# A change to a kernel

A Trainium2 kernel in Tile. Each change is traced through the code before it is run; then its result is given, and at the end why.

## The inputs

The reference program's inputs, by name, type and shape:

~~~text
x: float32 [16, 64, 64, 128]
L0_conv_wf0: float32 [128, 128]
L0_conv_uf0: float32 [128, 128]
L0_conv_bf0: float32 [128]
L0_conv_wf1: float32 [128, 128]
L0_conv_uf1: float32 [128, 128]
L0_conv_bf1: float32 [128]
L0_conv_wi: float32 [128, 128]
L0_conv_ui: float32 [128, 128]
L0_conv_bi: float32 [128]
L0_conv_wo: float32 [128, 128]
L0_conv_uo: float32 [128, 128]
L0_conv_bo: float32 [128]
L0_conv_wc: float32 [128, 128]
L0_conv_uc: float32 [128, 128]
L0_conv_bc: float32 [128]
L1_attn_gamma: float32 [128]
L1_attn_beta: float32 [128]
L1_attn_w_qkv: float32 [128, 384]
L1_attn_w_out: float32 [128, 128]
L1_attn_b_out: float32 [128]
L1_attn_conv_w: float32 [8, 1, 33, 1]
L1_ffn_W: float32 [128, 128]
L1_ffn_V: float32 [128, 128]
L1_ffn_gamma: float32 [128]
L1_ffn_beta: float32 [128]
~~~

## The kernel

This version passes the check below. Parts that the changes do not touch are left out, as marked.

~~~python
from contextlib import ExitStack
import concourse.bass as bass
import concourse.tile as tile
from concourse import bass_isa, mybir
from concourse.masks import make_identity
from concourse._compat import with_exitstack
F32 = mybir.dt.float32
AF = mybir.ActivationFunctionType
ALU = mybir.AluOpType
AX = mybir.AxisListType
PSUM = bass.MemoryType.PSUM
DRAM = bass.MemoryType.DRAM
P = 128
# ... lines 14 to 19 left out
def group_stats(nc, tc, x, ident, mhalf, gmean, grstd):
    B, D0, D1, F = x.shape
    N = D0 * D1
    K = N // P
    GS = 4
    with ExitStack() as ctx:
        cp = ctx.enter_context(tc.tile_pool(name="gs_c", bufs=1))
        ld = ctx.enter_context(tc.tile_pool(name="gs_ld", bufs=3))
        sp = ctx.enter_context(tc.tile_pool(name="gs_s", bufs=2))
# ... lines 29 to 37 left out
        mv = cp.tile([P, B, 2], F32, name="gs_mv")
# ... lines 39 to 41 left out
            st = sp.tile([P, K // 4, 6], F32, tag="st", name="gs_st")
# ... lines 43 to 59 left out
        var = cp.tile([P, B], F32, name="gs_var")
        nc.vector.tensor_copy(var, vg)
        inv_std(nc, cp, grstd, var, mhalf, "gs")
def lstm_grid(nc, tc, x, w, u, bias, ident, mhalf, gmean, grstd, t1, acc):
    B, D0, D1, F = x.shape
    C = 32
    T = P // B
    xv = x.rearrange("b i j f -> (i j) b f")
    tv = t1.rearrange("b n f -> n b f")
    with ExitStack() as ctx:
        cp = ctx.enter_context(tc.tile_pool(name="ls_c", bufs=1))
        ld = ctx.enter_context(tc.tile_pool(name="ls_ld", bufs=6))
        wk = ctx.enter_context(tc.tile_pool(name="ls_wk", bufs=3))
        sm = ctx.enter_context(tc.tile_pool(name="ls_sm", bufs=4))
        ps_z = ctx.enter_context(tc.tile_pool(name="ls_psz", bufs=5, space=PSUM))
        ps_t = ctx.enter_context(tc.tile_pool(name="ls_pst", bufs=1, space=PSUM))
# ... lines 76 to 90 left out
        for d in range(D0 + D1 - 1):
            lo, hi = max(0, d - D1 + 1), min(d, D0 - 1) + 1
            hp, hn = hs[(d + 1) % 2], hs[d % 2]
            cpv, cn = cs[(d + 1) % 2], cs[d % 2]
            for i0 in range(lo, hi, C):
                n = min(C, hi - i0)
                ncol = n * B
                tiles = [(k, i0 + k * T, min(T, hi - i0 - k * T)) for k in range(-(-n // T))]
                xt = ld.tile([P, 4, F], F32, tag="xt", name="ls_xt")
# ... lines 100 to 102 left out
                xp = ps_t.tile([P, 4 * P], F32, tag="xp", name="ls_xp")
# ... lines 104 to 106 left out
                nc.vector.tensor_tensor(
                    xn[:, :n], xp[:, :ncol].rearrange("p (c b) -> p c b", b=B),
                    gmean[:, None, :].to_broadcast([P, n, B]), ALU.subtract,
                )
                nc.gpsimd.tensor_tensor(xn[:, :n], xn[:, :n], grstd[:, None, :].to_broadcast([P, n, B]), ALU.mult)
# ... lines 112 to 118 left out
                hsum = wk.tile([P, C * B], F32, tag="hsum", name="ls_hsum")
                nc.vector.tensor_add(hsum[:, :ncol], hu, hl)
                gates = []
                for g, hin in enumerate((hu, hl, hsum[:, :ncol], hsum[:, :ncol], hsum[:, :ncol])):
                    z = ps_z.tile([P, C * B], F32, tag="z", name="ls_z")
                    nc.tensor.matmul(z[:, :ncol], wt[g], xr, start=True, stop=False)
                    nc.tensor.matmul(z[:, :ncol], ut[g], hin, start=False, stop=True)
                    a = wk.tile([P, C * B], F32, tag=f"g{g}", name=f"ls_g{g}")
                    nc.scalar.activation(a[:, :ncol], z[:, :ncol], AF.Tanh if g == 4 else AF.Sigmoid, bias=bt[g])
                    gates.append(a[:, :ncol])
                f0, f1, it, ot, cand = gates
                nc.vector.tensor_mul(f0, f0, cu)
                nc.gpsimd.tensor_mul(f1, f1, cl)
                nc.vector.tensor_mul(it, it, cand)
                nc.vector.tensor_add(f0, f0, f1)
                nc.vector.tensor_add(co, f0, it)
                nc.scalar.activation(cand, co, AF.Tanh)
                nc.vector.tensor_mul(ho, ot, cand)
# ... lines 137 to 166 stand in the diff
def double_inv_std(nc, pool, r1, r2, v2, var, mhalf, tag):
    inv_std(nc, pool, r1, var, mhalf, tag + "a")
    nc.gpsimd.tensor_mul(v2, r1, r1)
    nc.gpsimd.tensor_mul(v2, v2, var)
    inv_std(nc, pool, r2, v2, mhalf, tag + "b")
def column(nc, pool, vec, name):
    a = pool.tile([P, 1], F32, name=name)
    nc.sync.dma_start(out=a, in_=vec.rearrange("(p o) -> p o", o=1))
    return a
def head_mask(nc, pool, heads):
    mask = pool.tile([P, heads], F32, name="head_mask")
    nc.gpsimd.memset(mask, 1.0)
    dh = P // heads
    for base, sign in ((0, 1), (dh - 1, -1)):
        nc.gpsimd.affine_select(
            out=mask, in_=mask, compare_op=ALU.is_ge, fill=0.0, base=base,
            pattern=[[-dh * sign, heads]], channel_multiplier=sign,
        )
    return mask
def by_head(nc, pool, src, mask, name):
    heads, m = mask.shape[1], src.shape[1]
    a = pool.tile([P, heads, m], F32, tag=name, name=name)
    nc.gpsimd.tensor_tensor(
        a, src[:, None, :].to_broadcast([P, heads, m]), mask[:, :, None].to_broadcast([P, heads, m]), ALU.mult
    )
    return a
def landmarks(nc, tc, acc, gamma, beta, wqkv, mask, ident, ql, kl, pinvT):
    B, M = ql.shape[1:]
    H = mask.shape[1]
    NP = H // 2
    W = NP * P
    ITERS = 6
    GROUP = 4
    with ExitStack() as ctx:
        cp = ctx.enter_context(tc.tile_pool(name="lm_c", bufs=1))
        wk = ctx.enter_context(tc.tile_pool(name="lm_wk", bufs=GROUP))
        ps = ctx.enter_context(tc.tile_pool(name="lm_ps", bufs=8, space=PSUM))
        def bank():
            return ps.tile([P, NP, P], F32, tag="bank", name="lm_bank")
        gm = cp.tile([P, 1], F32, name="lm_gm")
        nc.vector.tensor_scalar(gm, gamma, 1.0 / M, None, ALU.mult)
        xl = cp.tile([P, M, B], F32, name="lm_xl")
        nc.vector.tensor_scalar(xl, acc, gm, beta, ALU.mult, ALU.add)
        step = 512 // B
        for w, (dst, scale) in enumerate(((ql, 0.25), (kl, 1.0))):
            for i in range(0, M, step):
                p = ps.tile([P, step, B], F32, tag="bank", name="lm_bank")
                nc.tensor.matmul(p, wqkv[:, w * P : (w + 1) * P], xl[:, i : i + step, :], start=True, stop=True)
                nc.scalar.activation(dst[:, :, i : i + step].rearrange("p b i -> p i b"), p, AF.Copy, scale=scale)
        eyes = []
        for v in (7.0, 15.0, 13.0):
            e = cp.tile([P, NP, P], F32, name=f"lm_eye{int(v)}")
            nc.vector.tensor_scalar(e, ident[:, None, :].to_broadcast([P, NP, P]), v, None, ALU.mult)
            eyes.append(e)
        X = cp.tile([P, B, NP, P], F32, name="lm_x")
# ... lines 222 to 224 left out
        for b in range(B):
            qm = by_head(nc, wk, ql[:, b, :], mask, "lm_qm")
            s = ps.tile([P, NP, M], F32, tag="bank", name="lm_bank")
# ... lines 228 to 246 left out
        top = cp.tile([P, 2], F32, name="lm_top")
# ... lines 248 to 264 left out
        for b0 in range(0, B, GROUP):
            bs = range(b0, min(b0 + GROUP, B))
            z, zT = {}, {}
            for b in bs:
                z[b] = wk.tile([P, NP, P], F32, tag="z", name="lm_z")
                zT[b] = wk.tile([P, NP, P], F32, tag="zT", name="lm_zT")
                nc.vector.tensor_scalar(z[b], XT[:, b], z_scale, None, ALU.mult)
                nc.vector.tensor_scalar(zT[b], X[:, b], z_scale, None, ALU.mult)
            for it in range(ITERS):
                a, xzT = {}, {}
                for b in bs:
                    a[b] = eye_minus(0, products(XT[:, b], z[b]), "a")
                    t = products(z[b], XT[:, b])
                    xzT[b] = wk.tile([P, NP, P], F32, tag="xzT", name="lm_xzT")
                    nc.scalar.copy(xzT[b], t)
                for b in bs:
                    a[b] = eye_minus(1, products(xzT[b], a[b]), "b")
                for b in bs:
                    a[b] = eye_minus(2, products(xzT[b], a[b]), "a")
                for b in bs:
                    pT = products(a[b], zT[b])
                    if it + 1 < ITERS:
                        p = products(zT[b], a[b])
                        z[b] = wk.tile([P, NP, P], F32, tag="z", name="lm_z")
                        nc.scalar.mul(z[b], p, 0.25)
                        zT[b] = wk.tile([P, NP, P], F32, tag="zT", name="lm_zT")
                        nc.scalar.mul(zT[b], pT, 0.25)
                    else:
                        zT[b] = wk.tile([P, NP, P], F32, tag="zT", name="lm_zT")
# ... lines 294 to 301 stand in the diff
        ps = ctx.enter_context(tc.tile_pool(name="cb_ps", bufs=2, space=PSUM))
        flat = dram.tile([P * (row + 1)], F32, name="cb_flat")
        zero = sp.tile([P, row + 1], F32, name="cb_zero")
        nc.vector.memset(zero, 0.0)
        nc.sync.dma_start(out=flat.rearrange("(m c) -> m c", m=P), in_=zero)
        first = P - KS // 2
        nc.sync.dma_start(
            out=flat.rearrange("(m c) -> m c", m=P)[:, :row].rearrange("m (h c) -> m h c", h=H)[:, :, first : first + KS],
            in_=conv_w.rearrange("h a k c -> (a c) h k").to_broadcast([P, H, KS]),
        )
        tm = sp.tile([P, H, 3, P], F32, name="cb_tm")
        nc.sync.dma_start(out=tm.rearrange("m h s p -> m (h s p)"), in_=flat[: P * row].rearrange("(m c) -> m c", m=P))
        for h in range(H):
            t = ps.tile([P, 3, P], F32, tag="t", name="cb_t")
            for s in range(3):
                nc.tensor.transpose(t[:, s, :], tm[:, h, s, :], ident)
            nc.vector.tensor_copy(bands[:, h], t[:, 1, :])
# ... lines 319 to 583 stand in the diff
    L = N // CH
    S = 8
    NB = L // S
    GI = 2
    FLIGHT = 4
    WARM = 12
    AGREE = 2.0 ** -18
    NG = B // GI
    W = GI * CH
    with ExitStack() as ctx:
        cp = ctx.enter_context(tc.tile_pool(name="rc_c", bufs=1))
        vT = cp.tile([P, P], F32, name="rc_vT")
        scale = cp.tile([P, 1], F32, name="rc_scale")
        shift = cp.tile([P, 1], F32, name="rc_shift")
        res = cp.tile([P, NG], F32, name="rc_res")
        with ExitStack() as fast:
            lx = fast.enter_context(tc.tile_pool(name="rc_lx", bufs=3))
            wsp = fast.enter_context(tc.tile_pool(name="rc_wsp", bufs=FLIGHT * NB))
            tp = fast.enter_context(tc.tile_pool(name="rc_tp", bufs=4))
            st = fast.enter_context(tc.tile_pool(name="rc_st", bufs=FLIGHT))
            ps_z = fast.enter_context(tc.tile_pool(name="rc_psz", bufs=4, space=PSUM))
            ps_t = fast.enter_context(tc.tile_pool(name="rc_pst", bufs=4, space=PSUM))
            v = cp.tile([P, P], F32, name="rc_v")
            nc.sync.dma_start(out=v, in_=ffn_v)
            vp = ps_t.tile([P, 4, P], F32, tag="t", name="rc_t")
            nc.tensor.transpose(vp[:, 0, :], v, ident)
            nc.vector.tensor_copy(vT, vp[:, 0, :])
            mv = cp.tile([P, 2], F32, name="rc_mv")
            nc.vector.bn_aggr(mv, wx_stats.rearrange("p c s -> p (c s)"))
# ... lines 613 to 616 left out
            class Group:
                pass
            def begin(g):
                gr = Group()
# ... lines 621 to 624 left out
                half = N // 2
                for i in range(GI):
                    for h in range(2):
# ... lines 628 to 631 left out
                        for k in reversed(range(NB)):
                            src = w[:, :, k * S : (k + 1) * S].rearrange("p c s -> p s c")
# ... lines 634 to 638 left out
                gr.a = st.tile([P, GI, CH], F32, tag="a", name="rc_a")
                gr.b = st.tile([P, GI, CH], F32, tag="b", name="rc_b")
                gr.y0 = st.tile([P, GI, CH], F32, tag="y0", name="rc_y0")
# ... lines 642 to 660 left out
            def step(gr, s):
                y = gr.ws[s // S][:, s % S]
                nc.vector.tensor_add(y, product(gr), y)
                nc.scalar.activation(y, y, AF.Sigmoid)
                gr.last = y
# ... lines 666 to 668 left out
                tt = tp.tile([P, GI, S, H], F32, tag="tt", name="rc_tt")
# ... lines 670 to 702 left out
def in_order(nc, tc, wx, t2, vT, scale, shift, ident, out):
    B, H, N = wx.shape
    SB = 512 // B
    with ExitStack() as ctx:
        cp = ctx.enter_context(tc.tile_pool(name="io_c", bufs=1))
        ld = ctx.enter_context(tc.tile_pool(name="io_ld", bufs=1))
        wk = ctx.enter_context(tc.tile_pool(name="io_wk", bufs=1))
        ps_z = ctx.enter_context(tc.tile_pool(name="io_psz", bufs=4, space=PSUM))
        ps_t = ctx.enter_context(tc.tile_pool(name="io_pst", bufs=2, space=PSUM))
        state = cp.tile([P, B], F32, name="io_state")
        nc.vector.memset(state, 0.0)
        with tc.For_i(0, N, P) as n0:
            wt = ld.tile([P, B, P], F32, tag="wt", name="io_wt")
            nc.gpsimd.dma_start(out=wt, in_=wx[:, :, bass.ds(n0, P)].rearrange("b h t -> h b t"))
            tt = ld.tile([P, B, H], F32, tag="tt", name="io_tt")
# ... lines 718 to 721 left out
            last = state
            for s in range(0, P, SB):
                z = ps_z.tile([P, SB, B], F32, tag="z", name="io_z")
                nc.tensor.matmul(z, ident, ws[:, s : s + SB, :], start=True, stop=True)
                for t in range(SB):
                    nc.tensor.matmul(z[:, t, :], vT, last, start=False, stop=True, skip_group_check=True)
                    last = ys[:, s + t, :]
                    nc.scalar.activation(last, z[:, t, :], AF.Sigmoid)
            nc.vector.tensor_copy(state, last)
            for b in range(0, B, 4):
                yp = ps_t.tile([P, 4, P], F32, tag="t", name="io_t")
                for k in range(4):
                    nc.tensor.transpose(yp[:, k, :], ys[:, :, b + k], ident)
                nc.vector.tensor_add(tt[:, b : b + 4, :], yp, tt[:, b : b + 4, :])
            nc.gpsimd.dma_start(out=out[:, bass.ds(n0, P), :].rearrange("b t f -> t b f"), in_=tt)
GATES = ("f0", "f1", "i", "o", "c")
_INS = (
    ["x"]
    + [f"L0_conv_{k}{g}" for g in GATES for k in "wub"]
    + [f"L1_attn_{k}" for k in ("gamma", "beta", "w_qkv", "w_out", "b_out", "conv_w")]
    + [f"L1_ffn_{k}" for k in ("W", "V", "gamma", "beta")]
# ... lines 743 to 745 left out
def kernel_body(ctx: ExitStack, tc: tile.TileContext, ins: dict, out: bass.AP):
    nc = tc.nc
    x = ins["x"]
    B, D0, D1, F = x.shape
    N = D0 * D1
    HEADS = ins["L1_attn_conv_w"].shape[0]
    const = ctx.enter_context(tc.tile_pool(name="const", bufs=1))
    dram = ctx.enter_context(tc.tile_pool(name="scratch", bufs=1, space=DRAM))
    ident = const.tile([P, P], F32, name="ident")
    make_identity(nc, ident)
    mhalf = const.tile([P, 32], F32, name="mhalf")
    nc.gpsimd.memset(mhalf, -0.5)
    mask = head_mask(nc, const, HEADS)
    wqkv = const.tile([P, 3 * P], F32, name="wqkv")
    nc.sync.dma_start(out=wqkv, in_=ins["L1_attn_w_qkv"])
# ... lines 761 to 767 stand in the diff
    wx_stats = const.tile([P, B * N // 512, 6], F32, name="wx_stats")
    with tc.tile_pool(name="lmk", bufs=1) as lmk:
        ql = lmk.tile([P, B, D0], F32, name="ql")
        kl = lmk.tile([P, B, D0], F32, name="kl")
        with tc.tile_pool(name="first", bufs=1) as first:
            acc = first.tile([P, D0, B], F32, name="acc")
            gmean = first.tile([P, B], F32, name="gmean")
            grstd = first.tile([P, B], F32, name="grstd")
            group_stats(nc, tc, x, ident, mhalf, gmean, grstd)
            lw = [[ins[f"L0_conv_{k}{g}"] for g in GATES] for k in "wub"]
            lstm_grid(nc, tc, x, *lw, ident, mhalf, gmean, grstd, t1, acc)
            landmarks(nc, tc, acc, gamma, beta, wqkv, mask, ident, ql, kl, pinvT)
        attention(
            nc, tc, t1, gamma, beta, wqkv, ins["L1_attn_w_out"], ins["L1_attn_b_out"], ins["L1_attn_conv_w"],
            ins["L1_ffn_W"], mask, ident, mhalf, dram, ql, kl, pinvT, t2, wx, wx_stats,
        )
    recurrence(
        nc, tc, wx, wx_stats, t2, ins["L1_ffn_V"], fgamma, fbeta, ident, mhalf, out.rearrange("b i j f -> b (i j) f")
# ... lines 786 to 798 left out
        for i, (shape, dtype) in enumerate(_OUTS)
# ... lines 800 to 804 left out
~~~

## The check

Each version is built for the chip and then run in the instruction-level simulator with its race detector on. The run must end, and the outputs must be finite and agree with the reference within bounds. A version can fail by a data race, a semaphore race, a deadlock, NaN or inf, wrong values, a read of memory that it has not written, or a refusal by the build. The simulator fills memory that was never written with NaN and refuses most reads of bytes that still belong to an earlier tile. Tile gives a tile its slot at its first write; tiles of one tag take their slots in the order in which the code first writes them, while other ready work may be reordered; a deadlock over slots is found when the kernel is built.

## Change 1, to the kernel above

~~~diff
--- before.py
+++ after.py
@@ -137,30 +137,29 @@
                 hq = ps_t.tile([P, 4, P], F32, tag="hq", name="ls_hq")
                 for k, i, c in tiles:
                     nc.tensor.transpose(hq[: c * B, k, :], ho[:, k * P : k * P + c * B], ident)
-                tt = wk.tile([P, 4, F], F32, tag="tt", name="ls_tt")
-                mv = sm.tile([P, 4, 2], F32, tag="mv", name="ls_mv")
+                tt = wk.tile([P, 4, F + 4], F32, tag="tt", name="ls_tt")
                 for k, i, c in tiles:
                     q = c * B
-                    nc.vector.tensor_add(tt[:q, k, :], hq[:q, k, :], xt[:q, k, :])
-                    s = d + (D1 - 1) * i
-                    nc.sync.dma_start(out=tv[s : s + (D1 - 1) * (c - 1) + 1 : D1 - 1], in_=tt[:q, k, :])
+                    nc.vector.tensor_add(tt[:q, k, 0:F], hq[:q, k, :], xt[:q, k, :])
                     st = sm.tile([P, 6], F32, tag="st", name="ls_st")
-                    nc.vector.bn_stats(st[:q], tt[:q, k, :])
-                    nc.vector.bn_aggr(mv[:q, k, :], st[:q])
+                    nc.vector.bn_stats(st[:q], tt[:q, k, 0:F])
+                    nc.vector.bn_aggr(tt[:q, k, F : F + 2], st[:q])
                 full = [t for t in tiles if t[2] == T]
                 parts = [(P, 0, len(full))] if full else []
                 parts += [(c * B, k, k + 1) for k, i, c in tiles if c < T]
-                r1 = sm.tile([P, 4], F32, tag="r1", name="ls_r1")
                 r2 = sm.tile([P, 4], F32, tag="r2", name="ls_r2")
                 v2 = sm.tile([P, 4], F32, tag="v2", name="ls_v2")
                 for q, k0, k1 in parts:
-                    double_inv_std(nc, sm, r1[:q, k0:k1], r2[:q, k0:k1], v2[:q, k0:k1], mv[:q, k0:k1, 1], mhalf, "ls")
-                    nc.gpsimd.tensor_mul(r2[:q, k0:k1], r2[:q, k0:k1], r1[:q, k0:k1])
+                    var, r1, r12 = (tt[:q, k0:k1, F + j] for j in (1, 2, 3))
+                    double_inv_std(nc, sm, r1, r2[:q, k0:k1], v2[:q, k0:k1], var, mhalf, "ls")
+                    nc.gpsimd.tensor_mul(r12, r2[:q, k0:k1], r1)
                 yq = ps_t.tile([P, 4 * P], F32, tag="yq", name="ls_yq")
                 for k, i, c in tiles:
                     q = c * B
                     y = wk.tile([P, F], F32, tag="y", name="ls_y")
-                    nc.vector.tensor_scalar(y[:q], tt[:q, k, :], mv[:q, k, 0:1], r2[:q, k : k + 1], ALU.subtract, ALU.mult)
+                    nc.vector.tensor_scalar(y[:q], tt[:q, k, 0:F], tt[:q, k, F : F + 1], tt[:q, k, F + 3 :], ALU.subtract, ALU.mult)
+                    s = d + (D1 - 1) * i
+                    nc.sync.dma_start(out=tv[s : s + (D1 - 1) * (c - 1) + 1 : D1 - 1], in_=tt[:q, k, :])
                     nc.tensor.transpose(yq[:, k * P : k * P + q], y[:q], ident[:q, :q])
                 ar = acc[:, i0 : i0 + n].rearrange("p c b -> p (c b)")
                 nc.vector.tensor_add(ar, ar, yq[:, :ncol])
@@ -294,8 +293,8 @@
                         nc.scalar.mul(zT[b], pT, 0.25)
                         nc.sync.dma_start(out=pinvT[b], in_=zT[b].rearrange("p n m -> p (n m)"))
 def conv_bands(nc, tc, conv_w, dram, ident, bands, edges):
+    H, _, KS, _ = conv_w.shape
     E = edges.shape[2]
-    H, _, KS, _ = conv_w.shape
     row = H * 3 * P
     with ExitStack() as ctx:
         sp = ctx.enter_context(tc.tile_pool(name="cb_s", bufs=1))
@@ -319,265 +318,395 @@
             nc.vector.tensor_copy(edges[P - E :, h], t[P - E :, 0, 0:E])
             nc.vector.tensor_copy(edges[0:E, h], t[0:E, 2, P - E :])
 def attention(nc, tc, t1, gamma, beta, wqkv, w_out, b_out, conv_w, ffn_w, mask, ident, mhalf, dram, ql, kl, pinvT, t2, wx, wx_stats):
-    B, N, F = t1.shape
+    B, N, FW = t1.shape
+    F = P
     H = mask.shape[1]
     M = kl.shape[2]
     DH = F // H
     K = N // P
-    Q = K // 4
+    C = 4
+    Q = K // C
     NP = H // 2
-    W = NP // 2 * P
-    W2 = 2 * DH
-    E = 32
+    E = W2 = 2 * DH
+    GC = C * P
+    BF = mybir.dt.bfloat16
     with ExitStack() as ctx:
         cp = ctx.enter_context(tc.tile_pool(name="at_c", bufs=1))
         bands = cp.tile([P, H, P], F32, name="bands")
         edges = cp.tile([P, H, E], F32, name="edges")
         conv_bands(nc, tc, conv_w, dram, ident, bands, edges)
-        big = ctx.enter_context(tc.tile_pool(name="at_big", bufs=2))
-        one = ctx.enter_context(tc.tile_pool(name="at_one", bufs=1))
+        big = ctx.enter_context(tc.tile_pool(name="at_big", bufs=2 * Q))
         wk = ctx.enter_context(tc.tile_pool(name="at_wk", bufs=2))
         sm = ctx.enter_context(tc.tile_pool(name="at_sm", bufs=3))
-        ps_m = ctx.enter_context(tc.tile_pool(name="at_psm", bufs=4, space=PSUM))
-        ps_t = ctx.enter_context(tc.tile_pool(name="at_pst", bufs=2, space=PSUM))
+        ps_q = ctx.enter_context(tc.tile_pool(name="at_psq", bufs=2, space=PSUM))
+        ps_s = ctx.enter_context(tc.tile_pool(name="at_pss", bufs=3, space=PSUM))
         ps_a = ctx.enter_context(tc.tile_pool(name="at_psa", bufs=1, space=PSUM))
-        def mm(shape):
-            return ps_m.tile(shape, F32, tag="mm", name="at_mm")
-        def tr():
-            return ps_t.tile([P, 4, P], F32, tag="tr", name="at_tr")
+        def quad():
+            return [ps_q.tile([P, 2, GC], F32, tag="quad", name="at_quad") for _ in range(2)]
+        def bank(shape):
+            return ps_s.tile(shape, F32, tag="bank", name="at_bank")
         wo = cp.tile([P, F], F32, name="at_wo")
         nc.sync.dma_start(out=wo, in_=w_out)
         bo = cp.tile([P, F], F32, name="at_bo")
         nc.sync.dma_start(out=bo, in_=b_out.rearrange("(o f) -> o f", o=1).to_broadcast([P, F]))
         wf = cp.tile([P, P], F32, name="at_wf")
         nc.sync.dma_start(out=wf, in_=ffn_w)
-        t = tr()
+        t = bank([P, C, P])
         nc.tensor.transpose(t[:, 0, :], wf, ident)
         wfT = cp.tile([P, P], F32, name="at_wfT")
         nc.vector.tensor_copy(wfT, t[:, 0, :])
         ones = cp.tile([P, P], F32, name="at_ones")
         nc.vector.memset(ones, 1.0)
+        ones_b = cp.tile([P, P], BF, name="at_onesb")
+        nc.vector.memset(ones_b, 1.0)
+        nth = cp.tile([P, 3], F32, name="at_nth")
+        nc.vector.tensor_reduce(nth, ident.rearrange("p (n s) -> p s n", n=NP)[:, 0:3, :], AX.X, ALU.add)
+        minus = cp.tile([P, 2, M], F32, name="at_minus")
+        nc.vector.tensor_scalar(minus, nth[:, 0:2, None].to_broadcast([P, 2, M]), -1.0, None, ALU.mult)
+        heads = cp.tile([P, 2, DH], F32, name="at_heads")
+        nc.vector.memset(heads, 0.0)
+        for j in range(2):
+            nc.vector.memset(heads[j * M : (j + 1) * M, j, :], 1.0)
         V = cp.tile([P, K, F], F32, name="at_v")
-        ga, av = [], []
+        R = cp.tile([P, K, H, DH], F32, name="at_R")
+        tops, avs = [], []
         for k in range(2):
-            a = cp.tile([P, NP, 2, DH + 1], F32, name=f"at_ga{k}")
+            a = cp.tile([P, C, P], F32, name=f"at_top{k}")
             nc.vector.memset(a, 0.0)
-            for j in range(2):
-                nc.vector.memset(a[j * M : (j + 1) * M, :, j, DH : DH + 1], 1.0)
-            ga.append(a)
+            tops.append(a)
             a = cp.tile([P, NP, 2, DH], F32, name=f"at_av{k}")
             nc.vector.memset(a, 0.0)
-            av.append(a)
+            avs.append(a)
+        def quarter(n):
+            return slice(n * W2, (n + 1) * W2)
         class Image:
+            pass
+        class Group:
             pass
         def prepare(b):
             im = Image()
             im.b = b
             im.qm = by_head(nc, wk, ql[:, b, :], mask, "at_qm").rearrange("p h m -> p (h m)")
             im.km = by_head(nc, wk, kl[:, b, :], mask, "at_km").rearrange("p h m -> p (h m)")
-            im.PB = wk.tile([P, NP, P], F32, tag="pb", name="at_pb")
+            im.PB = wk.tile([P, NP, P], F32, tag="pb", name="at_pb", bufs=1)
             nc.sync.dma_start(out=im.PB.rearrange("p n m -> p (n m)"), in_=pinvT[b])
-            im.T = big.tile([P, K, F], F32, tag="T", name="at_T")
-            nc.sync.dma_start(out=im.T, in_=t1[b].rearrange("(k p) f -> p k f", p=P))
-            im.mv = sm.tile([P, K, 2], F32, tag="mv", name="at_mv")
-            for k in range(K):
-                st = sm.tile([P, 6], F32, tag="st", name="at_st")
-                nc.vector.bn_stats(st, im.T[:, k, :])
-                nc.vector.bn_aggr(im.mv[:, k, :], st)
-            im.r1 = sm.tile([P, K], F32, tag="r1", name="at_r1")
-            im.r2 = sm.tile([P, K], F32, tag="r2", name="at_r2")
-            v2 = sm.tile([P, K], F32, tag="v2", name="at_v2")
-            double_inv_std(nc, sm, im.r1, im.r2, v2, im.mv[:, :, 1], mhalf, "at")
-            im.QT = big.tile([P, N], F32, tag="QT", name="at_QT")
-            im.KT = one.tile([P, N], F32, tag="KT", name="at_KT")
-            im.mxq = sm.tile([P, NP, Q], F32, tag="mxq", name="at_mxq")
+            im.mxq = sm.tile([P, NP, Q], F32, tag="mxq", name="at_mxq", bufs=2)
+            im.groups = []
             return im
-        def project(im, q):
-            T = im.T
-            cols = slice(q * 4 * P, (q + 1) * 4 * P)
-            y = wk.tile([P, 4, F], F32, tag="y", name="at_y")
-            xh = wk.tile([P, 4, F], F32, tag="xh", name="at_xh")
-            xp = tr()
-            for c in range(4):
-                k = 4 * q + c
-                nc.vector.tensor_scalar(
-                    y[:, c, :], T[:, k, :], im.mv[:, k, 0:1], im.r1[:, k : k + 1], ALU.subtract, ALU.mult
-                )
-                nc.scalar.mul(xh[:, c, :], y[:, c, :], im.r2[:, k : k + 1])
-                nc.tensor.transpose(xp[:, c, :], xh[:, c, :], ident)
-            nc.gpsimd.tensor_add(y, y, bo[:, None, :].to_broadcast([P, 4, F]))
-            nc.gpsimd.tensor_add(T[:, 4 * q : 4 * q + 4, :], T[:, 4 * q : 4 * q + 4, :], y)
-            xT = wk.tile([P, 4 * P], F32, tag="xT", name="at_xT")
-            nc.scalar.activation(xT, xp.rearrange("p c n -> p (c n)"), AF.Identity, bias=beta, scale=gamma)
-            qp = mm([P, 4 * P])
-            nc.tensor.matmul(qp, wqkv[:, 0:P], xT, start=True, stop=True)
-            nc.scalar.mul(im.QT[:, cols], qp, 0.25)
-            kp = mm([P, 4 * P])
-            nc.tensor.matmul(kp, wqkv[:, P : 2 * P], xT, start=True, stop=True)
-            nc.vector.tensor_copy(im.KT[:, cols], kp)
-            vp = mm([P, 4, F])
-            for c in range(4):
-                nc.tensor.matmul(vp[:, c], xT[:, c * P : (c + 1) * P], wqkv[:, 2 * P : 3 * P], start=True, stop=True)
-            nc.any.tensor_copy(V[:, 4 * q : 4 * q + 4, :], vp)
-            ss = [mm([P, 4 * P]) for _ in range(NP)]
-            for n in range(NP):
-                ch = slice(n * W2, (n + 1) * W2)
-                nc.tensor.matmul(ss[n], im.qm[ch, n * P : (n + 1) * P], im.KT[ch, cols], start=True, stop=True)
-            for n in range(NP):
-                nc.vector.tensor_reduce(im.mxq[:, n, q : q + 1], ss[n], AX.X, ALU.max)
+        def load(im, g):
+            gr = Group()
+            gr.im, gr.g = im, g
+            gr.tiles, gr.cols = slice(C * g, C * g + C), slice(g * GC, (g + 1) * GC)
+            gr.T = big.tile([P, C, FW], F32, tag="T", name="at_T")
+            nc.sync.dma_start(out=gr.T, in_=t1[im.b, gr.cols, :].rearrange("(k p) f -> p k f", p=P))
+            im.groups.append(gr)
+        def normalise(gr):
+            T, x = gr.T, gr.T[:, :, 0:F]
+            nb = sm.tile([P, 3, C], F32, tag="nb", name="at_nb")
+            for k, r in ((0, 3), (1, 2)):
+                nc.gpsimd.tensor_tensor(nb[:, k], T[:, :, F], T[:, :, F + r], ALU.mult)
+            nc.gpsimd.tensor_scalar(nb[:, 0:2], nb[:, 0:2], -1.0, None, ALU.mult)
+            nc.gpsimd.tensor_scalar(nb[:, 2], T[:, :, F + 2], 1.0, None, ALU.add)
+            gr.xh = wk.tile([P, C, F], F32, tag="xh", name="at_xh")
+            for c in range(C):
+                nc.scalar.activation(
+                    gr.xh[:, c, :], x[:, c, :], AF.Identity, bias=nb[:, 0, c : c + 1], scale=T[:, c, F + 3 : F + 4]
+                )
+            for c in range(C):
+                nc.gpsimd.tensor_scalar(
+                    x[:, c, :], x[:, c, :], nb[:, 2, c : c + 1], nb[:, 1, c : c + 1], ALU.mult, ALU.add
+                )
+            nc.gpsimd.tensor_tensor(x, x, bo[:, None, :].to_broadcast([P, C, F]), ALU.add)
+        def turn(gr):
+            p = bank([P, C, P])
+            for c in range(C):
+                nc.tensor.transpose(p[:, c, :], gr.xh[:, c, :], ident)
+            gr.xT = wk.tile([P, GC], F32, tag="xT", name="at_xT")
+            nc.scalar.activation(gr.xT, p.rearrange("p c n -> p (c n)"), AF.Identity, bias=beta, scale=gamma)
+        def project(gr):
+            p = bank([P, GC])
+            nc.tensor.matmul(p, wqkv[:, P : 2 * P], gr.xT, start=True, stop=True)
+            gr.KT = big.tile([P, GC], F32, tag="KT", name="at_KT", bufs=Q)
+            nc.scalar.copy(gr.KT, p)
+            p = bank([P, GC])
+            nc.tensor.matmul(p, wqkv[:, 0:P], gr.xT, start=True, stop=True)
+            gr.QT = big.tile([P, GC], F32, tag="QT", name="at_QT", bufs=2 * Q - 2)
+            nc.scalar.mul(gr.QT, p, 0.25)
+            p = bank([P, C, F])
+            for c in range(C):
+                nc.tensor.matmul(p[:, c], gr.xT[:, c * P : (c + 1) * P], wqkv[:, 2 * P : 3 * P], start=True, stop=True)
+            nc.scalar.copy(V[:, gr.tiles, :], p)
+        def greatest(gr):
+            s = quad()
+            for n in range(NP):
+                nc.tensor.matmul(
+                    s[n // 2][:, n % 2], gr.im.qm[quarter(n), n * P : (n + 1) * P], gr.KT[quarter(n)], start=True, stop=True
+                )
+            for i in range(2):
+                nc.vector.tensor_reduce(gr.im.mxq[:, 2 * i : 2 * i + 2, gr.g], s[i], AX.X, ALU.max)
         def shift(im):
             mx = sm.tile([P, NP], F32, tag="mx", name="at_mx")
             nc.vector.tensor_reduce(mx, im.mxq, AX.X, ALU.max)
             dg = wk.tile([P, NP, P], F32, tag="dg", name="at_dg", bufs=1)
             for n in range(NP):
                 nc.gpsimd.tensor_scalar(dg[:, n, :], ident, mx[:, n : n + 1], None, ALU.mult)
-            mp = mm([P, NP * P])
-            nc.tensor.matmul(mp, ones, dg.rearrange("p n m -> p (n m)"), start=True, stop=True)
-            im.mb = wk.tile([P, NP * P], F32, tag="mb", name="at_mb", bufs=1)
-            nc.any.tensor_copy(im.mb, mp)
+            p = bank([P, NP, P])
+            nc.tensor.matmul(p, ones, dg, start=True, stop=True)
+            part = wk.tile([P, NP, P], BF, tag="part", name="at_part", bufs=1)
+            rest = wk.tile([P, NP, P], F32, tag="dg", name="at_rest", bufs=1)
+            nc.scalar.mul(part, p, -1.0)
+            nc.vector.scalar_tensor_tensor(rest, p, -1.0, part, ALU.mult, ALU.subtract)
+            put = wk.tile([P, NP, P], F32, tag="put", name="at_put", bufs=1)
+            nc.vector.tensor_scalar(put, part, nth[:, 0:1], None, ALU.mult)
+            nc.scalar.copy(part, rest)
+            nc.vector.tensor_tensor(rest, rest, part, ALU.subtract)
+            nc.vector.scalar_tensor_tensor(put, part, nth[:, 1:2], put, ALU.mult, ALU.add)
+            im.minus = wk.tile([P, NP, P], BF, tag="minus", name="at_mx3", bufs=1)
+            nc.vector.scalar_tensor_tensor(im.minus, rest, nth[:, 2:3], put, ALU.mult, ALU.add)
             im.ap = ps_a.tile([P, 2, P], F32, tag="ap", name="at_ap")
-        def halves(lhs, rhs, k):
-            out = [mm([P, 2, W]) for _ in range(2)]
-            for c in range(2):
-                for j in range(2):
-                    rows = slice(j * M, (j + 1) * M)
+        def weigh(gr):
+            s = quad()
+            im = gr.im
+            for n in range(NP):
+                nc.tensor.matmul(
+                    s[n // 2][:, n % 2].rearrange("p (c m) -> p c m", c=C), ones_b[n * W2 : n * W2 + 3, :],
+                    im.minus[n * W2 : n * W2 + 3, n : n + 1, :].to_broadcast([3, C, P]), start=True, stop=False,
+                )
+            for c in range(C):
+                for n in range(NP):
                     nc.tensor.matmul(
-                        out[j][:, c, :], lhs[rows, (k + c) * P : (k + c + 1) * P], rhs[rows, j * W : (j + 1) * W],
-                        start=True, stop=True,
+                        s[n // 2][:, n % 2, c * P : (c + 1) * P], gr.KT[quarter(n), c * P : (c + 1) * P],
+                        im.qm[quarter(n), n * P : (n + 1) * P], start=False, stop=(c == C - 1),
                     )
-            return out
-        def values(im, k):
-            e = wk.tile([P, 2, 2, W], F32, tag="e", name="at_e", bufs=3)
-            for j, s in enumerate(halves(im.KT, im.qm, k)):
-                nc.vector.tensor_tensor(
-                    e[:, j], s, im.mb[:, None, j * W : (j + 1) * W].to_broadcast([P, 2, W]), ALU.subtract
-                )
-            nc.scalar.activation(e, e, AF.Exp)
-            for c in range(2):
+            gr.e = wk.tile([P, NP, C, P], F32, tag="e", name="at_e")
+            for i in range(2):
+                nc.scalar.activation(
+                    gr.e[:, 2 * i : 2 * i + 2].rearrange("p n c m -> p (n c m)"), s[i].rearrange("p n m -> p (n m)"), AF.Exp
+                )
+        def values(gr):
+            for c in range(C):
+                k = C * gr.g + c
                 for w in range(2):
                     for n in range(NP):
-                        ch = slice(n * W2, (n + 1) * W2)
                         nc.tensor.matmul(
-                            im.ap[ch, w], ones[:, 0:W2] if w else V[:, k + c, ch],
-                            e[:, n // 2, c, (n % 2) * P : (n % 2 + 1) * P],
-                            start=(k == 0 and c == 0 and w == 0), stop=(k + c == K - 1), skip_group_check=True,
+                            gr.im.ap[quarter(n), w], ones[:, 0:W2] if w else V[:, k, quarter(n)], gr.e[:, n, c, :],
+                            start=(k == 0 and w == 0), stop=(k == K - 1), skip_group_check=True,
                         )
-        def combine(im):
-            im.G, AV = ga[im.b % 2], av[im.b % 2]
+        def convolve(half, pair):
+            lo, hi = half * K // 2, (half + 1) * K // 2
+            cv = bank([P, 2, K // 2, DH])
+            for j in range(2):
+                h = 2 * pair + j
+                vh = V[:, :, h * DH : (h + 1) * DH]
+                nc.tensor.matmul(cv[:, j], bands[:, h, :], vh[:, lo:hi], start=True, stop=True)
+                first, last = slice(0, E), slice(P - E, P)
+                for rows, tok, d in ((last, first, -1), (first, last, 1)):
+                    a, z = max(lo, -d), min(hi, K - d)
+                    nc.tensor.matmul(
+                        cv[tok, j, a - lo : z - lo], edges[rows, h, :], vh[rows, a + d : z + d],
+                        start=False, stop=True, skip_group_check=True,
+                    )
+            nc.scalar.copy(
+                R[:, lo:hi, 2 * pair : 2 * pair + 2, :].rearrange("p k h d -> p h k d"), cv
+            )
+        def gather(im):
             asb = wk.tile([P, 2, P], F32, tag="asb", name="at_asb", bufs=1)
             nc.scalar.copy(asb, im.ap)
-            at = tr()
+            at = bank([P, C, P])
             for w in range(2):
                 nc.tensor.transpose(at[:, w, :], asb[:, w, :], ident)
+            im.AV = avs[im.b % 2]
             rs = sm.tile([P, NP], F32, tag="rs", name="at_rs")
             nc.vector.reciprocal(rs, at[:, 1, :].rearrange("p (n c) -> p n c", n=NP)[:, :, 0])
             for j in range(2):
                 rows = slice(j * M, (j + 1) * M)
                 nc.vector.tensor_tensor(
-                    AV[rows, :, j, :], at[rows, 0, :].rearrange("p (n j d) -> p n j d", n=NP, j=2)[:, :, j, :],
+                    im.AV[rows, :, j, :], at[rows, 0, :].rearrange("p (n j d) -> p n j d", n=NP, j=2)[:, :, j, :],
                     rs[rows, :, None].to_broadcast([M, NP, DH]), ALU.mult,
                 )
-            gp = mm([P, NP, 2, DH])
-            for n in range(NP):
-                nc.tensor.matmul(gp[:, n], im.PB[:, n, :], AV[:, n], start=True, stop=True)
-            nc.vector.tensor_copy(im.G[:, :, :, 0:DH], gp)
-            im.R = one.tile([P, K, H, DH], F32, tag="R", name="at_R")
-            for h in range(H):
-                cv = mm([P, K, DH])
-                vh = V[:, :, h * DH : (h + 1) * DH]
-                nc.tensor.matmul(cv, bands[:, h, :], vh, start=True, stop=True)
-                first, last = slice(0, E), slice(P - E, P)
-                for rows, fro, tok, to in ((last, slice(0, K - 1), first, slice(1, K)), (first, slice(1, K), last, slice(0, K - 1))):
+        def combine(im):
+            p = bank([P, NP, W2])
+            for n in range(NP):
+                nc.tensor.matmul(p[:, n], im.PB[:, n, :], im.AV[:, n], start=True, stop=True)
+            im.G = wk.tile([P, NP, W2], F32, tag="G", name="at_G")
+            nc.vector.tensor_copy(im.G, p)
+        def compare(gr):
+            s = quad()
+            for c in range(C):
+                for n in range(NP):
                     nc.tensor.matmul(
-                        cv[tok, to], edges[rows, h, :], vh[rows, fro], start=False, stop=True, skip_group_check=True
+                        s[n // 2][:, n % 2, c * P : (c + 1) * P], gr.QT[quarter(n), c * P : (c + 1) * P],
+                        gr.im.km[quarter(n), n * P : (n + 1) * P], start=True, stop=True,
                     )
-                nc.any.tensor_copy(im.R[:, :, h, :], cv)
-        def attend(im, q):
-            ot = wk.tile([P, 4, F], F32, tag="ot", name="at_ot")
-            for c0 in range(0, 4, 2):
-                k0 = 4 * q + c0
-                m1 = sm.tile([P, 2, 2, H // 2], F32, tag="m1", name="at_m1")
-                e = wk.tile([P, 2, 2, W], F32, tag="e", name="at_e", bufs=3)
-                for j, s in enumerate(halves(im.QT, im.km, k0)):
-                    s4 = s.rearrange("p c (h m) -> p (c h) m", m=M)
-                    mj = m1[:, j].rearrange("p c h -> p (c h)")
-                    nc.vector.tensor_reduce(mj, s4, AX.X, ALU.max)
-                    nc.vector.tensor_tensor(
-                        e[:, j].rearrange("p c (h m) -> p (c h) m", m=M), s4,
-                        mj[:, :, None].to_broadcast([P, H, M]), ALU.subtract,
-                    )
-                nc.scalar.activation(e, e, AF.Exp)
-                for c in range(2):
-                    et = tr()
-                    for n in range(NP):
-                        nc.tensor.transpose(et[:, n, :], e[:, n // 2, c, (n % 2) * P : (n % 2 + 1) * P], ident)
-                    eT = wk.tile([P, NP, P], F32, tag="eT", name="at_eT")
-                    nc.any.tensor_copy(eT, et)
-                    o = ps_a.tile([P, H, DH + 1], F32, tag="o", name="at_o")
-                    for n in range(NP):
-                        nc.tensor.matmul(o[:, 2 * n : 2 * n + 2, :], eT[:, n, :], im.G[:, n], start=True, stop=True)
-                    r = sm.tile([P, H], F32, tag="r", name="at_r")
-                    nc.vector.reciprocal(r, o[:, :, DH])
-                    oc = ot[:, c0 + c, :].rearrange("p (h d) -> p h d", h=H)
-                    nc.vector.tensor_tensor(oc, o[:, :, 0:DH], r[:, :, None].to_broadcast([P, H, DH]), ALU.mult)
-                    nc.gpsimd.tensor_add(oc, oc, im.R[:, k0 + c])
-            return im, q, ot
-        def output(im, q, ot):
-            tiles, cols = slice(4 * q, 4 * q + 4), slice(q * 4 * P, (q + 1) * 4 * P)
-            op = tr()
-            for c in range(4):
-                nc.tensor.transpose(op[:, c, :], ot[:, c, :], ident)
-            oT = wk.tile([P, 4, P], F32, tag="tT", name="at_tT", bufs=3)
-            nc.any.tensor_copy(oT, op)
-            wp = mm([P, 4, F])
-            for c in range(4):
-                nc.tensor.matmul(wp[:, c, :], oT[:, c, :], wo, start=True, stop=True)
-            u = wk.tile([P, 4, F], F32, tag="u", name="at_u")
-            nc.vector.tensor_add(u, wp, im.T[:, tiles, :])
-            nc.sync.dma_start(out=t2[im.b, cols, :].rearrange("(k p) f -> p k f", p=P), in_=u)
-            mu = sm.tile([P, 4, 2], F32, tag="mu", name="at_mu")
-            for c in range(4):
+            gr.top = tops[gr.g % 2]
+            to = gr.top.rearrange("p c (n s) -> p n c s", n=NP)
+            for n in range(NP):
+                nc.vector.tensor_reduce(
+                    to[:, n, :, 0:2], s[n // 2][:, n % 2].rearrange("p (c j m) -> p c j m", c=C, j=2), AX.X, ALU.max
+                )
+        def turn_top(gr):
+            p = bank([P, C, P])
+            for c in range(C):
+                nc.tensor.transpose(p[:, c, :], gr.top[:, c, :], ident)
+            gr.tT = wk.tile([P, GC], F32, tag="topT", name="at_topT", bufs=1)
+            nc.scalar.copy(gr.tT, p.rearrange("p c n -> p (c n)"))
+        def soften(gr):
+            s = quad()
+            m2 = minus.rearrange("p j m -> p (j m)")
+            for n in range(NP):
+                nc.tensor.matmul(s[n // 2][:, n % 2], m2[quarter(n)], gr.tT[quarter(n)], start=True, stop=False)
+            for n in range(NP):
+                nc.tensor.matmul(
+                    s[n // 2][:, n % 2], gr.im.km[quarter(n), n * P : (n + 1) * P], gr.QT[quarter(n)], start=False, stop=True
+                )
+            gr.eT = wk.tile([P, NP, GC], F32, tag="eT", name="at_eT", bufs=1)
+            for i in range(2):
+                nc.scalar.activation(
+                    gr.eT[:, 2 * i : 2 * i + 2].rearrange("p n t -> p (n t)"), s[i].rearrange("p n t -> p (n t)"), AF.Exp
+                )
+        def attend(gr):
+            den = bank([P, GC])
+            for n in range(NP):
+                nc.tensor.matmul(den[quarter(n)], heads.rearrange("p j d -> p (j d)"), gr.eT[:, n, :], start=True, stop=True)
+            o = bank([P, GC])
+            for n in range(NP):
+                nc.tensor.matmul(o[quarter(n)], gr.im.G[:, n, :], gr.eT[:, n, :], start=True, stop=True)
+            dT = wk.tile([P, GC // 32, 2, DH], F32, tag="dT", name="at_dT", bufs=1)
+            nc.vector.transpose(dT.rearrange("p t j d -> p (t j d)"), den)
+            rT = sm.tile([P, GC // 32, 2], F32, tag="rT", name="at_rT")
+            nc.vector.reciprocal(rT, dT[:, :, :, 0])
+            rd = wk.tile([P, GC], F32, tag="rd", name="at_rd", bufs=1)
+            nc.vector.transpose(rd, rT[:, :, :, None].to_broadcast([P, GC // 32, 2, DH]))
+            gr.oT = wk.tile([P, GC], F32, tag="oT", name="at_oT")
+            nc.vector.tensor_tensor(gr.oT, o, rd, ALU.mult)
+        def add_convolved(gr):
+            p = bank([P, C, P])
+            for c in range(C):
+                nc.tensor.transpose(p[:, c, :], R[:, C * gr.g + c].rearrange("p h d -> p (h d)"), ident)
+            nc.vector.tensor_tensor(gr.oT, p.rearrange("p c n -> p (c n)"), gr.oT, ALU.add)
+        def output(gr):
+            p = bank([P, C, F])
+            for c in range(C):
+                nc.tensor.matmul(p[:, c, :], gr.oT[:, c * P : (c + 1) * P], wo, start=True, stop=True)
+            u = wk.tile([P, C, F], F32, tag="u", name="at_u")
+            nc.vector.tensor_tensor(u, p, gr.T[:, :, 0:F], ALU.add)
+            nc.sync.dma_start(out=t2[gr.im.b, gr.cols, :].rearrange("(k p) f -> p k f", p=P), in_=u)
+            mu = sm.tile([P, C, 2], F32, tag="mu", name="at_mu")
+            for c in range(C):
                 st = sm.tile([P, 6], F32, tag="st", name="at_st")
                 nc.vector.bn_stats(st, u[:, c, :])
                 nc.vector.bn_aggr(mu[:, c, :], st)
-            r3 = sm.tile([P, 4], F32, tag="r3", name="at_r3")
+            r3 = sm.tile([P, C], F32, tag="r3", name="at_r3")
             inv_std(nc, sm, r3, mu[:, :, 1], mhalf, "at3")
-            zp = tr()
-            for c in range(4):
-                z = wk.tile([P, F], F32, tag="z", name="at_z", bufs=4)
-                nc.vector.tensor_scalar(z, u[:, c, :], mu[:, c, 0:1], r3[:, c : c + 1], ALU.subtract, ALU.mult)
-                nc.tensor.transpose(zp[:, c, :], z, ident)
-            zT = wk.tile([P, 4, P], F32, tag="tT", name="at_tT", bufs=3)
-            nc.any.tensor_copy(zT, zp)
-            fp = mm([P, 4 * P])
-            nc.tensor.matmul(fp, wfT, zT.rearrange("p c n -> p (c n)"), start=True, stop=True)
-            nc.vector.bn_stats(wx_stats[:, im.b * Q + q, :], fp)
-            fx = wk.tile([P, 4 * P], F32, tag="fx", name="at_fx")
-            nc.any.tensor_copy(fx, fp)
-            nc.sync.dma_start(out=wx[im.b, :, cols], in_=fx)
-        now = None
-        for b in range(B + 1):
-            following = prepare(b) if b < B else None
-            left = None
-            for q in range(Q):
-                done = attend(now, q) if now else None
-                if following:
-                    if q < Q // 2:
-                        project(following, 2 * q)
-                        project(following, 2 * q + 1)
-                    else:
-                        if q == Q // 2:
-                            shift(following)
-                        for k in range((q - Q // 2) * 8, (q - Q // 2 + 1) * 8, 2):
-                            values(following, k)
-                if left:
-                    output(*left)
-                left = done
-            if left:
-                output(*left)
-            if following:
-                combine(following)
-            now = following
+            nb = sm.tile([P, C], F32, tag="nb3", name="at_nb3")
+            nc.gpsimd.tensor_tensor(nb, mu[:, :, 0], r3, ALU.mult)
+            nc.gpsimd.tensor_scalar(nb, nb, -1.0, None, ALU.mult)
+            gr.z = wk.tile([P, C, F], F32, tag="z", name="at_z", bufs=1)
+            for c in range(C):
+                nc.scalar.activation(gr.z[:, c, :], u[:, c, :], AF.Identity, bias=nb[:, c : c + 1], scale=r3[:, c : c + 1])
+        def turn_output(gr):
+            p = bank([P, C, P])
+            for c in range(C):
+                nc.tensor.transpose(p[:, c, :], gr.z[:, c, :], ident)
+            gr.zT = wk.tile([P, GC], F32, tag="zT", name="at_zT", bufs=1)
+            nc.scalar.copy(gr.zT, p.rearrange("p c n -> p (c n)"))
+        def feed(gr):
+            p = bank([P, GC])
+            nc.tensor.matmul(p, wfT, gr.zT, start=True, stop=True)
+            nc.vector.bn_stats(wx_stats[:, gr.im.b * Q + gr.g, :], p)
+            fx = wk.tile([P, GC], F32, tag="fx", name="at_fx", bufs=1)
+            nc.scalar.copy(fx, p)
+            nc.sync.dma_start(out=wx[gr.im.b, :, gr.cols], in_=fx)
+        images = {}
+        pending = []
+        def flush():
+            while pending:
+                values(pending.pop())
+        def quads_of(q, slot):
+            order = [(4, 3), (5, 1), (5, 3), (6, 1), (6, 3), (7, 0), (7, 1), (7, 3)]
+            return order.index((q, slot)) if (q, slot) in order else None
+        def step(s):
+            b, q = divmod(s, Q)
+            nxt = images.get(b) if b < B else None
+            before = images.get(b - 1)
+            cur = before.groups[q] if before else None
+            prev = images[(s - Q - 1) // Q].groups[(s - Q - 1) % Q] if s > Q else None
+            def between(slot):
+                g = quads_of(q, slot)
+                if nxt and g is not None:
+                    weigh(nxt.groups[g])
+                flush()
+                if nxt and g is not None:
+                    pending.append(nxt.groups[g])
+            if cur:
+                compare(cur)
+            if nxt and q < Q // 2:
+                turn(nxt.groups[2 * q])
+            if prev:
+                output(prev)
+            between(0)
+            if before and q == 0:
+                gather(before)
+            if before and q < 2:
+                convolve(1, 2 * q)
+            if nxt and 0 < q <= Q // 2:
+                greatest(nxt.groups[2 * q - 1])
+                if q == Q // 2:
+                    shift(nxt)
+            if cur:
+                turn_top(cur)
+            if nxt and q < Q // 2:
+                normalise(nxt.groups[2 * q + 1])
+                project(nxt.groups[2 * q])
+            between(1)
+            if before and q == 0:
+                combine(before)
+            if before and q < 2:
+                convolve(1, 2 * q + 1)
+            if nxt and q > Q // 2:
+                convolve(0, q - Q // 2 - 1)
+            if cur:
+                soften(cur)
+            if nxt and q < Q // 2:
+                turn(nxt.groups[2 * q + 1])
+            if prev:
+                turn_output(prev)
+            between(2)
+            if nxt and q < Q // 2:
+                greatest(nxt.groups[2 * q])
+                if q + 1 < Q // 2:
+                    normalise(nxt.groups[2 * q + 2])
+                project(nxt.groups[2 * q + 1])
+            between(3)
+            if nxt and q == Q - 1:
+                convolve(0, 3)
+            if cur:
+                attend(cur)
+            if prev:
+                feed(prev)
+            if cur:
+                add_convolved(cur)
+            if q < Q // 2 - 1 and nxt:
+                for g in (2 * q + 4, 2 * q + 5):
+                    if g < Q:
+                        load(nxt, g)
+            if q == Q - 2 and b + 1 < B:
+                images[b + 1] = prepare(b + 1)
+                for g in range(2):
+                    load(images[b + 1], g)
+            if q == Q - 1 and b + 1 < B:
+                for g in range(2, 4):
+                    load(images[b + 1], g)
+                normalise(images[b + 1].groups[0])
+        with tc.manual_schedule(
+            engines={mybir.EngineType.PE, mybir.EngineType.DVE, mybir.EngineType.Activation, mybir.EngineType.Pool}
+        ):
+            images[0] = prepare(0)
+            for g in range(4):
+                load(images[0], g)
+            normalise(images[0].groups[0])
+            for s in range(Q * (B + 1) + 1):
+                step(s)
 def recurrence(nc, tc, wx, wx_stats, t2, ffn_v, gamma, beta, ident, mhalf, out):
     B, H, N = wx.shape
     CH = P
@@ -761,7 +890,7 @@
     gamma, beta, fgamma, fbeta = (
         column(nc, const, ins[f"L1_{k}"], k) for k in ("attn_gamma", "attn_beta", "ffn_gamma", "ffn_beta")
     )
-    t1 = dram.tile([B, N, F], F32, name="t1")
+    t1 = dram.tile([B, N, F + 4], F32, name="t1")
     t2 = dram.tile([B, N, F], F32, name="t2")
     wx = dram.tile([B, P, N], F32, name="wx")
     pinvT = dram.tile([B, P, HEADS // 2 * P], F32, name="pinvT")
~~~

### Trace

1. The diff in order.
 - lstm_grid: `tt` widens to `[P, 4, F + 4]`; `mv` and the `r1` tile go; statistics land in columns F..F+3; the `tv` DMA moves below the statistics.
 - conv_bands: two lines swap.
 - attention: row width FW; new pools `big` (16), `ps_q` (2), `ps_s` (3), `ps_a` (1); tags T, KT, QT, xh, e, G and others; constants nth, minus, heads, tops, R; stage functions; `step(s)`; everything under `tc.manual_schedule` for PE, DVE, Activation and Pool.
 - kernel_body: `t1` becomes `[B, N, F + 4]`.

2. lstm columns. `bn_aggr(tt[:q, k, F : F + 2], ...)` writes mean and variance. `var, r1, r12` are columns F+1, F+2, F+3; `double_inv_std` writes F+2, and the gpsimd multiply writes F+3. Does the DMA carry an unwritten column? All 132 columns of rows 0..q-1 are written before `dma_start(... in_=tt[:q, k, :])`, and `parts` covers each k once. `t1` has 132 columns. Closed.

3. Sizes. `quads_of` names q up to 7, so Q=8, K=32, N=4096, D0=M=64, H=8, NP=4, W2=32. Four tiles of T=128/B images for C=32 give B=16.

4. PSUM space. A quad tile is 2·512·4 = 4096 B, two banks, times 2 = four banks; `bank` takes three; `ap` takes one. Eight in all, and the pool in conv_bands is closed by its own ExitStack. Fits.

5. SBUF in bytes per partition, small tiles rounded to 32. const 5408 and ql, kl 8192: 13600. cp: bands 4096, edges 1024, five 512 tiles 2560, ones_b 256, nth 32, minus 512, heads 128, V and R 32768, tops 4096, avs 1024: 46496. big: T 16·2112 = 33792, KT 16384, QT 14·2048 = 28672: 78848. wk: qm, km 8192; pb 2048; xh, xT 8192; dg 2048, part 1024, put 2048, minus 1024; e 16384; asb 1024; G 1024; topT 2048; eT 8192; dT, rd 4096; oT, u 8192; z, zT, fx 6144: 71680. sm: about 1400 plus the temporaries of `inv_std`, whose lines are left out. Sum about 212030 against about 208 KiB, the Trainium skill's usable figure on its SBUF page. It fits narrowly; the left-out temporaries have about 800 bytes.

6. Accumulation flags in `values`. `start=(k == 0 and w == 0)`: for k=0 each n clears the bank's bits in its own quadrant, and w=1 then finds clear bits and overwrites. The Trainium skill's PSUM page gives the clear as bank × written quadrants, so other quadrants keep theirs. Group order: (4,3) queues 0, slot 0 of q=5 flushes it, and (7,3) flushes 6 and queues 7; `between(0)` of the next step flushes 7 before `gather(before)`. Closed.

7. Row tiles in one bank? In weigh, soften, greatest and compare, row tile 32n writes only `s[n // 2][:, n % 2]`, its own bank. `den[quarter(n)]` uses all 128 rows and separate column tiles. Closed.

8. Operands. Pool instructions in normalise, shift and output read SBUF only. DVE instructions on PSUM have one PSUM tensor input each. `nth` is 1 where p mod 32 = s; `tops` holds maxima at columns 32n+j, so `minus` subtracts head j's maximum. Consistent.

9. V and R overlap between images. At q=1, `project(groups[2])` rewrites V tiles 8..11 and `project(groups[3])` tiles 12..15 after slot 2. `convolve(1, 2q)` and `convolve(1, 2q+1)` precede that `project(groups[3])`; the only low tile they need is 15. R's low half is rewritten from q=5, after cur's groups 0..3 are done. Closed.

10. Slots with prefetch. T: (b,7) is last read at step (b+2)·8, and (b+2,7) loads at (b+2)·8+1; closed. QT with 14: (b,0) is read at (b+1)·8, and its successor (b+1,6) is written at (b+1)·8+3; closed. KT: weigh ends at q=7, and the next write is at q=0; closed.

11. `PB` has bufs=1. PB(b+1) is fetched in `prepare` at b·8+6, while `combine(b)` reads PB(b) at (b+1)·8. Can this block the T loads on SP? SP is not in the `engines` set, so ready loads may go ahead. No certain fault.

12. `km`: `by_head(nc, wk, kl[:, b, :], mask, "at_km")` makes tag at_km in wk, `bufs=2`, written by `nc.gpsimd.tensor_tensor`. How many images hold a km at once? At s = b·8+6, `images[b + 1] = prepare(b + 1)`. The live ones are then b-1 (`before`, whose group 7 is still to run `compare` and `soften`), b, and b+1. For b=1, s=14: km(2) must reuse the slot of km(0), which is last read by `soften(images[0].groups[7])` at s=15. The same trip b=0 has no earlier image, so s=6 is free.

13. Can s=15 finish while Pool waits on km(2)? Pool is listed in the manual order, so what follows km(2) in the code stays behind it. Step 15, with prev = image 0 group 6: `output(prev)` issues `nc.gpsimd.tensor_tensor(nb, ...)` on Pool, behind km(2). Its `nc.scalar.activation(gr.z[...], ..., bias=nb...)` needs nb, so Activation stops there. Later in Activation's order comes `nc.scalar.copy(gr.tT, ...)` of `turn_top(cur)`. `soften(cur)` on PE reads `gr.tT` and then `gr.im.km`, so it cannot run. It is the last reader of km(0).

14. The ring: km(2) on Pool → release of km(0) → soften on PE → tT on Activation → z on Activation → nb on Pool → km(2). Does any member have a second path? qm(0) ended with weigh at s=7, so only km blocks; the order inside step 15 puts `output(prev)` before `turn_top(cur)`. No line breaks the ring.

15. Weighing. Arithmetic, bank use and the new columns hold up. The space margin is thin but positive on the printed lines. The km ring is met whenever B is at least 3 and the listed engines keep code order, which is what the manual schedule states by its form. A slot deadlock is found when the kernel is built, before any value is computed. The forecast is a deadlock over the two at_km slots; the remaining doubt is how strictly the manual order is held.

Verdict before the run: it deadlocks (chance of passing: 14 in 100).

### Result

The version deadlocked.

~~~text
DeadlockException: Deadlock detected!
Tile at_pb_25193 (needed by I-25194, InstDMACopy from kernel.py::392) is waiting for a slot of tag 'pb' of pool 'at_wk' (bufs=1); all of that tag's slots are held by at_pb_23523.
Tile at_km_25191 (needed by I-25192, InstTensorTensor from kernel.py::188) is waiting for a slot of tag 'at_km' (without tag= or offset=, a tile's tag is its name) of pool 'at_wk' (bufs=2); all of that tag's slots are held by at_km_22856, at_km_23521.
Tile at_T_25996 (needed by I-25997, InstDMACopy from kernel.py::401) is waiting for a slot of tag 'T' of pool 'at_big' (bufs=16); all of that tag's slots are held by at_T_23058, at_T_23526, at_T_23528, at_T_23717, at_T_23719, at_T_23946, at_T_23948, at_T_24166, at_T_24168, at_T_25196, at_T_25198, at_T_25499, at_T_25501, at_T_25774, at_T_25776, at_T_25994.
Tile at_quad_25319 (needed by I-25321, InstMatmult from kernel.py::471) is waiting for a slot of tag 'quad' of pool 'at_psq' (bufs=2); all of that tag's slots are held by at_quad_25255, at_quad_25256.
If the tiles on a line above must be live at the same time, raise bufs= for their tag or give some of them another tag.
  line 930, in kernel: with tile.TileContext(nc) as tc:
~~~

## Trying a fix

Steps 12 to 14 found this: at_km_25191 is km(2), held out by at_km_22856 and at_km_23521, images 0 and 1. The pb, T and quad lines are waits behind it. Writing km in `shift` keeps two live; a third buffer, 2048 bytes, exceeds step 5's margin.

~~~diff
--- before.py
+++ after.py
@@ -388,5 +388,4 @@
             im.b = b
             im.qm = by_head(nc, wk, ql[:, b, :], mask, "at_qm").rearrange("p h m -> p (h m)")
-            im.km = by_head(nc, wk, kl[:, b, :], mask, "at_km").rearrange("p h m -> p (h m)")
             im.PB = wk.tile([P, NP, P], F32, tag="pb", name="at_pb", bufs=1)
             nc.sync.dma_start(out=im.PB.rearrange("p n m -> p (n m)"), in_=pinvT[b])
@@ -464,4 +463,5 @@
             im.minus = wk.tile([P, NP, P], BF, tag="minus", name="at_mx3", bufs=1)
             nc.vector.scalar_tensor_tensor(im.minus, rest, nth[:, 2:3], put, ALU.mult, ALU.add)
+            im.km = by_head(nc, wk, kl[:, im.b, :], mask, "at_km").rearrange("p h m -> p (h m)")
             im.ap = ps_a.tile([P, 2, P], F32, tag="ap", name="at_ap")
         def weigh(gr):
~~~

km(b) is now written at step 8b+4, after km(b-2) was last read at 8b-1 and before its own first use at 8b+8, so two slots serve. No space is added. PB still waits for `combine`, but only on SP, where the message shows later T loads holding slots. The accumulation groups and the values were hidden by the deadlock and remain the risk. Chance of passing: 77 in 100.

The patched version passed the check.

The patch cures the fault for the check, and the narrow SBUF total held; the patched version was not run on a chip. "The pb, T and quad lines are waits behind it" is false of the quad line: that wait stands ahead of `soften` on PE, inside the ring. The patch gives up only km's early write; prefetch and manual order stay. By the same reasoning, calling `prepare` and its first two loads after step 8b+7's `soften` should also remove the ring; that was not run.

## Why change 1 failed

The rule that decides, from the message and the code: with two slots, a third live tile waits until one of the two held slots is freed, here by the oldest one's last reader, and in a `tc.manual_schedule` region that lists Pool, whatever follows its write on Pool in that region waits too.

Before the change, the loop held only `now` and `following`, so two km tiles were live at once, and `attention` had no manual order to keep later Pool work behind a waiting write.

On a chip. The build stops while the instructions are being ordered, so no program exists and nothing reaches a chip.

The trace in hindsight. Steps 12 to 14 decided it. The message adds a tighter stop that the trace left out: PE likely halts at a `weigh` quad before it reaches `soften`, because the `AF.Exp` that frees the pair held there also stands behind `z`.

Step 6 is false in "(7,3) flushes 6": `between` calls `flush()` in every slot, so slot 2 of q=7 flushes 6, and (7,3) only queues 7. Its conclusion stands. Step 1 is false in calling `big` and `ps_a` new pools: both stood there before, and of the two only `big` changes its count, from 2 to 16. In step 3, T = 128/B counts grid cells, not images; B=16 is unaffected.

The doubt in step 11 is settled: at_T_25196 and at_T_25198 hold slots while at_pb_25193 waits, so loads pass it, and the patched version passed with `bufs=1` still on `pb`. Step 15's doubt about how strictly order is kept is settled by the cycle. Step 5 rested in part on the left-out lines of `inv_std`; the patched version, which adds no space, was built and passed.

To carry over. When a prefetch is added under a manual engine order, count the images whose tile of each tag is still to be read at the prefetch, and follow what the waiting write holds back on its own engine to see whether the slot's last reader lies behind it.
